# A change to a kernel

A Trainium2 kernel in raw Bass for eight cores. Each change is traced through the code before it is run; then its result is given, and at the end why.

## The inputs

From the reference program:

~~~python
kernel_name = 'mk_xattn_seq_d4_seqx_r4_e7bea6'
~~~

The reference program's inputs, by name, type and shape, before any split over the cores:

~~~text
x: float32 [8, 112, 256]
ctx_1024: float32 [8, 375, 256]
L0_xattn_sa_wq: float32 [256, 256]
L0_xattn_sa_bq: float32 [256]
L0_xattn_sa_wk: float32 [256, 256]
L0_xattn_sa_bk: float32 [256]
L0_xattn_sa_wv: float32 [256, 256]
L0_xattn_sa_bv: float32 [256]
L0_xattn_sa_wo: float32 [256, 256]
L0_xattn_sa_bo: float32 [256]
L0_xattn_ca_wq: float32 [256, 256]
L0_xattn_ca_bq: float32 [256]
L0_xattn_ca_wk: float32 [256, 256]
L0_xattn_ca_bk: float32 [256]
L0_xattn_ca_wv: float32 [256, 256]
L0_xattn_ca_bv: float32 [256]
L0_xattn_ca_wo: float32 [256, 256]
L0_xattn_ca_bo: float32 [256]
L0_xattn_ln1_g: float32 [256]
L0_xattn_ln1_b: float32 [256]
L0_xattn_ln2_g: float32 [256]
L0_xattn_ln2_b: float32 [256]
L0_xattn_ln3_g: float32 [256]
L0_xattn_ln3_b: float32 [256]
L0_xattn_router_w: float32 [256, 8]
L0_xattn_router_b: float32 [8]
L0_xattn_e_w1: float32 [8, 256, 1024]
L0_xattn_e_b1: float32 [8, 1024]
L0_xattn_e_w2: float32 [8, 1024, 256]
L0_xattn_e_b2: float32 [8, 256]
L1_xattn_ln1_g: float32 [256]
L1_xattn_ln1_b: float32 [256]
L1_xattn_ln2_g: float32 [256]
L1_xattn_ln2_b: float32 [256]
L1_xattn_ln3_g: float32 [256]
L1_xattn_ln3_b: float32 [256]
L1_xattn_a1_wq: float32 [256, 256]
L1_xattn_a1_wk: float32 [256, 256]
L1_xattn_a1_wv: float32 [256, 256]
L1_xattn_a1_wo: float32 [256, 256]
L1_xattn_a1_bo: float32 [256]
L1_xattn_a2_wq: float32 [256, 256]
L1_xattn_a2_wk: float32 [256, 256]
L1_xattn_a2_wv: float32 [256, 256]
L1_xattn_a2_wo: float32 [256, 256]
L1_xattn_a2_bo: float32 [256]
L1_xattn_ff_w1: float32 [256, 2048]
L1_xattn_ff_b1: float32 [2048]
L1_xattn_ff_w2: float32 [1024, 256]
L1_xattn_ff_b2: float32 [256]
L1_xattn_d_q1: float32 [1]
L1_xattn_d_k1: float32 [1]
L1_xattn_d_v1: float32 [1]
L1_xattn_d_w1: float32 [1]
L1_xattn_d_q2: float32 [1]
L1_xattn_d_k2: float32 [1]
L1_xattn_d_v2: float32 [1]
L1_xattn_d_w2: float32 [1]
L2_xattn_ln_g: float32 [256]
L2_xattn_ln_b: float32 [256]
L2_xattn_wq: float32 [256, 1024]
L2_xattn_bq: float32 [1024]
L2_xattn_wkv: float32 [256, 2048]
L2_xattn_bkv: float32 [2048]
L2_xattn_wo: float32 [1024, 256]
L2_xattn_bo: float32 [256]
L3_xattn_ln1_g: float32 [256]
L3_xattn_ln1_b: float32 [256]
L3_xattn_attn_qkv_w: float32 [768, 256]
L3_xattn_attn_qkv_b: float32 [768]
L3_xattn_attn_proj_w: float32 [256, 256]
L3_xattn_attn_proj_b: float32 [256]
L3_xattn_ln2_g: float32 [256]
L3_xattn_ln2_b: float32 [256]
L3_xattn_q_w: float32 [256, 256]
L3_xattn_q_b: float32 [256]
L3_xattn_k_w: float32 [256, 256]
L3_xattn_k_b: float32 [256]
L3_xattn_v_w: float32 [256, 256]
L3_xattn_v_b: float32 [256]
L3_xattn_ca_proj_w: float32 [256, 256]
L3_xattn_ca_proj_b: float32 [256]
L3_xattn_ln3_g: float32 [256]
L3_xattn_ln3_b: float32 [256]
L3_xattn_fc_w: float32 [1024, 256]
L3_xattn_fc_b: float32 [1024]
L3_xattn_proj_w: float32 [256, 1024]
L3_xattn_proj_b: float32 [256]
~~~

## The kernel

This version passes the check below. Parts that the changes do not touch are left out, as marked.

~~~python
from contextlib import ExitStack
import concourse.bass as bass
from concourse import mybir
F32 = mybir.dt.float32
BF16 = mybir.dt.bfloat16
F16 = mybir.dt.float16
U32 = mybir.dt.uint32
ALU = mybir.AluOpType
ACT = mybir.ActivationFunctionType
AX = mybir.AxisListType
NCORES = 8
T, D, M = 112, 256, 375
H = 16
HD, HD2 = D // H, 64
HT = 8
KT = D // 128
C, MC = 3, M // 3
E, FF = 8, 1024
FT = FF // 128
NG, GM = 2, FT // 2
MAGIC = 1.5 * 2.0 ** 23
EPS = 1e-5
NRING = 4
NP = 5
NT = 3
SLOTS = 4
HOME = [0, 1, 2, 3, "ff", "attn", 0, 1]
SLOT = KT * FF + FT * D
COLS = {}
# ... lines 30 to 44 left out
NCOL = sum(n for _, n in COLS.values())
ROWS = {name: i for i, name in enumerate([
# ... lines 47 to 49 left out
NROW = len(ROWS)
WEIGHTS = {
# ... lines 52 to 62 left out
    def __init__(self, name, kind, pre=None, res=None, quant=None, causal=False, cross=False, replace=False, **w):
        self.name, self.kind, self.pre, self.res = name, kind, pre, res
        self.quant, self.causal, self.cross, self.replace, self.w = quant, causal, cross, replace, w
        self.wide = kind == "wide"
        self.hd = HD2 if self.wide else HD
        self.per = 1 if cross else 4
        self.slots = H // self.per
        self.keys = M if cross else T
        self.chunk, self.chunks = (MC, C) if cross else (T, 1)
        self.halves = 2
# ... lines 73 to 78 left out
ROUTE = Layer("route", "route", pre=("L0_xattn_ln2_g", "L0_xattn_ln2_b"), replace=True)
L0LN = Layer("L0ln", "norm", pre=("L0_xattn_ln3_g", "L0_xattn_ln3_b"))
# ... lines 81 to 93 left out
L3CA = Layer("L3ca", "attn", pre=("L3_xattn_ln2_g", "L3_xattn_ln2_b"), res="L3_xattn_ca_proj_b", cross=True,
             q=("L3_xattn_q_w", 0), k=("L3_xattn_k_w", 0), v=("L3_xattn_v_w", 0), o=("L3_xattn_ca_proj_w", 0),
             bq=("L3_xattn_q_b", 0), bk=("L3_xattn_k_b", 0), bv=("L3_xattn_v_b", 0))
L3FF = Layer("L3ff", "gelu", pre=("L3_xattn_ln3_g", "L3_xattn_ln3_b"), res="L3_xattn_proj_b",
             w1=("L3_xattn_fc_w", 0), w2=("L3_xattn_proj_w", 0), b1=("L3_xattn_fc_b", 0))
LAYERS = [L0SA, L0CA, ROUTE, L0LN, L1A1, L1A2, L1FF, L2AT, L3SA, L3CA, L3FF]
BEFORE = {L.name: LAYERS[i - 1] for i, L in enumerate(LAYERS) if i}
SELF_ORDER = {
    "plain": "k0 q0 k1 s0 mx0 q1 s1 mx1 ex0 ex1 v s2 mx2 ve tp0 s3 mx3 rs0 te0 ex2 | tp1 av0 te1 ex3 | tp2 av1 te2 fin0 rs1 |"
             " tp3 av2 te3 tro0 | av3 |",
    "wide": "q0 q1 s0 mx0 q2 s1 mx1 ex0 q3 ex1 s2 mx2 tp0 s3 mx3 rs0 te0 ex2 | tp1 av0 te1 ex3 | tp2 av1 te2 fin0 rs1 |"
            " tp3 av2 te3 tro0 | av3 wh |",
    "quant": "k0 q0 v s0 mx0 s1 mx1 ve ex0 k1 q1 rc0 ex1 s2 mx2 sp0 rc1 s3 mx3 tp0 ex2 sp1 te0 | ex3 rc2 tp1 av0 sp2 te1 |"
             " rc3 tp2 av1 sp3 te2 fin0 | tp3 av2 te3 tro0 | av3 |",
}
def attention_steps(L, gap=(), after=(), fill=()):
    fill = list(fill)
# ... lines 111 to 131 left out
    else:
        for part in SELF_ORDER["wide" if L.wide else "quant" if L.quant else "plain"].split("|"):
            for word in part.split():
                kind = word.rstrip("0123456789")
                out.append((kind, L) + ((int(word[len(kind):]),) if len(kind) < len(word) else ()))
            out += fill.pop(0) if fill else []
    return out + [x for f in fill for x in f] + [("fin", L, 1), ("tro", L, 1)] + ([] if L.cross or L.wide else [("wh", L)]) + [("wo", L)]
def hidden_steps(L, gap=(), after=(), fill=()):
    fill = list(fill)
    out = [("ln", L)] + list(gap) + [("trx", L, 0), ("trx", L, 1), ("xb", L)] + list(after)
    for m in range(FT + 2):
        if m < FT:
            out += [("fg", L, m), ("fa", L, m)] if L.kind == "geglu" else [("fa", L, m)]
        if m >= 2:
            out.append(("f2", L, m - 2))
        if fill:
            out += fill.pop(0)
    return out + [("fx", L)]
def expert_steps(fill):
    out, groups = [], [(e, g) for e in range(E) for g in range(NG)]
    for i in range(len(groups) + 1):
# ... lines 153 to 163 left out
def context(L):
    keys = [[("kc", L, mt), ("kce", L, mt)] for mt in range(KT)]
    values = [[("vc", L, c), ("vce", L, c)] for c in range(C)]
    return keys, values
# ... lines 168 to 190 left out
RING = {"trx", "ctr", "q", "k", "v", "kc", "vc", "k2", "v2", "s", "tro", "wo", "fg", "fa", "eh", "bt", "rt1", "rt2", "rt3"}
EMPTIED_BY = {"v": "ve", "kc": "kce", "vc": "vce", "k2": "k2e", "v2": "v2e", "s": "ex"}
class Plan:
    def __init__(self):
        self.steps = network_steps()
        self.ring = self.order(lambda k, L: k in RING)
        self.slot = self.order(lambda k, L: k == "s")
        self.norm = self.order(lambda k, L: k in ("ln", "cl"))
        self.normed = self.order(lambda k, L: k == "ln")
        self.xb = self.order(lambda k, L: k == "xb")
        self.part = self.order(lambda k, L: k == "v2e" or k in ("ve", "kce", "vce") and not L.quant or k == "q" and L.cross and not L.quant)
        self.int = self.order(lambda k, L: k in ("q", "k", "ve", "kce", "vce") and bool(L.quant))
        self.raw_mask = self.order(lambda k, L: k == "k" and bool(L.quant))
        self.masked_q = self.order(lambda k, L: k == "qm")
        self.summed = self.order(lambda k, L: k == "rc")
        self.quant_max = self.order(lambda k, L: k == "mx" and bool(L.quant))
# ... lines 207 to 209 left out
                by = ("dve", "act") if not st[1].cross else ("act",)
                for eng in by:
                    counts[eng] += 1
                self.scaled[st[1].name, st[2]] = {eng: counts[eng] for eng in by}
        self.tp_act = self.order(lambda k, L: k == "te" and not L.quant)
        self.fin = self.order(lambda k, L: k == "fin")
        self.inverse = self.order(lambda k, L: k == "rs")
        self.y = self.order(lambda k, L: k in ("ew", "fx"))
        self.gate = self.order(lambda k, L: k == "fg")
    def order(self, wanted):
        out = {}
        for st in self.steps:
            if wanted(st[0], st[1]):
                out[self.key(st)] = len(out)
        return out
    @staticmethod
    def key(st):
        return (st[0], st[1].name if st[1] else "moe") + st[2:]
D_NAMES = ["L1_xattn_d_q1", "L1_xattn_d_k1", "L1_xattn_d_v1", "L1_xattn_d_w1",
           "L1_xattn_d_q2", "L1_xattn_d_k2", "L1_xattn_d_v2", "L1_xattn_d_w2"]
def network(nc, t, out):
    plan = Plan()
    steps, key_of = plan.steps, plan.key
    with ExitStack() as ctx:
        def sb(name, shape, dt=F32):
            return ctx.enter_context(nc.sbuf_tensor(name, shape, dt))
        def sem(name):
            return ctx.enter_context(nc.semaphore(name))
        def bank(name, dt=F32):
            return ctx.enter_context(nc.psum_tensor(name, [128, 512 if dt == F32 else 1024], dt))
        ident, ident16, identh = sb("ident", [128, 128]), sb("ident16", [128, 128], BF16), sb("identh", [128, 128], F16)
# ... lines 241 to 251 left out
        def col(name, i=0, n=1):
            return cols[:, COLS[name][0] + i:COLS[name][0] + i + n]
        def row(name):
            return rows[:, ROWS[name], :]
# ... lines 256 to 262 left out
        def span(buf, at, k, n):
            return buf[:, at:at + k * n].rearrange("p (k n) -> p k n", k=k)
# ... lines 265 to 277 left out
        LATE = [(2, L1_ATTN), (3, ["L2_xattn_wkv"]), ("ff", ["L1_xattn_ff_w1", "L1_xattn_ff_w2"]),
# ... lines 279 to 284 left out
                k, n = WEIGHTS[name][0] // 128, WEIGHTS[name][1]
                weight[name] = span(buf, at, k, n)
                at += k * n
        w_in = {name: sem("in_" + name) for name in weight}
        expert_in = [sem(f"expert_in{e}") for e in range(E)]
        x, xb, xn = sb("x", [T, D]), sb("xb", [T, D]), sb("xn", [T, D])
        hT = sb("hT", [128, KT, T])
        cT, ctok, cnT = sb("cT", [128, KT, M]), sb("ctok", [T, D]), sb("cnT", [128, KT, T])
        stats, mv, nrm = sb("stats", [T, 2, 6]), sb("mv", [T, 2, 2]), sb("nrm", [T, 2, 2])
        qT = sb("qT", [128, 8, T])
        qS = sb("q_split", [128, KT, 2, T], F16)
        qI = sb("q_int", [128, KT, T], BF16)
        raw = sb("raw", [128, 2, M])
# ... lines 298 to 307 left out
        P = sb("P", [128, NP, 4 * T])
        w2_low = sb("w2_low", [128, FT * D], F16)
        PT = sb("P_turned", [128, NT, 2 * 4 * T + 16], F16)
        PTI = PT[:].bitcast(BF16)
# ... lines 312 to 314 left out
        OT = sb("OT", [128, 8, T])
        hid = sb("hid", [128, 2, FT, T])
# ... lines 317 to 329 left out
        ring = [bank(f"ring{i}") for i in range(NRING)]
        TP = [bank(f"turned{i}") for i in range(2)]
        O = [bank(f"attn_out{i}") for i in range(2)]
        Y = O
        s = {n: sem(n) for n in [
            "ident_in", "cols_in", "half_in", "x_in", "ctx_in", "ctok_in", "rows_in", "route_in", "tables_done", "rows_done", "pad_done",
            "ring_full", "xb_done", "pool_chain", "dve_chain", "act_chain", "stat_done", "rstd_done", "xn_done", "ctok_normed",
            "part_done", "clipped", "int_done", "int_act", "q_masked", "max_done", "rq_done", "rc_done", "whole_max", "scaled_dve",
            "scaled_act", "tp_done", "tp_hi", "turned", "av_done",
            "inverse_done", "fin_done", "y_full", "y_free", "hid_split", "w2_high", "w2_split", "b1_high", "b1_split", "gate_full", "rt_max", "rt_exp", "rt_gap", "rt_w", "comb_done", "stored"]}
        ring_free = [sem(f"ring_free{i}") for i in range(NRING)]
        def ring_bank(key):
            return ring[plan.ring[key] % NRING]
        def ring_mark(key):
            return ring_free[plan.ring[key] % NRING]
        def wait_full(eng, key):
            eng.wait_ge(s["ring_full"], plan.ring[key] + 1)
        def wait_emptied(eng, key):
            u = plan.ring[key]
            eng.wait_ge(ring_free[u % NRING], u // NRING + 1)
        def wait_bank(eng, key):
            u = plan.ring[key]
            if u >= NRING:
                eng.wait_ge(ring_free[u % NRING], u // NRING)
        def wait_x(eng, L):
            if L is L0SA:
                eng.wait_ge(s["x_in"], 16)
            elif L is L0LN:
                eng.wait_ge(s["y_free"], plan.y["ew", "moe", E - 1] + 1)
            else:
                B = BEFORE[L.name]
                if B is L0LN:
                    eng.wait_ge(s["xn_done"], plan.normed["ln", B.name] + 1)
                elif "o" in B.w:
                    wait_emptied(eng, ("wo", B.name))
                else:
                    eng.wait_ge(s["y_free"], plan.y["fx", B.name] + 1)
        def wait_hT(eng, L, kind="trx"):
            for kt in range(KT):
                wait_emptied(eng, (kind, L.name, kt))
        def wait_weight(eng, w):
            eng.wait_ge(w_in[w[0]], 16)
        def wait_turned(eng, j):
            eng.wait_ge(s["turned"], j + 1)
        def wait_scaled(eng, L, n):
            for by, count in plan.scaled[L.name, n].items():
                eng.wait_ge(s["scaled_" + by], count)
        def wtile(w, kt, c0, n):
            return weight[w[0]][:, kt, w[1] + c0:w[1] + c0 + n]
        def parity(L):
            return LAYERS.index(L) % 2
        by_slot = {j: k for k, j in plan.slot.items()}
        def slot_before(j, back):
            return by_slot[j - back]
        layer_of = {L.name: L for L in LAYERS}
        def inv_delta(L, which):
            i = 4 * (L.quant - 1) + "qkvw".index(which)
            return dinv[:, i:i + 1]
        def raw_slot(key):
            return plan.int[key] % 2
        def wait_raw(eng, key):
            eng.wait_ge(s["int_done"], plan.int[key] - 1)
            done = sum(before[0] == "k" and v < plan.int[key] - 1 for before, v in plan.int.items())
            if done:
                eng.wait_ge(s["int_act"], done)
        def quant_source(st):
            kind, L = st[0], st[1]
            ringkey = ({"ve": "v", "kce": "kc", "vce": "vc"}.get(kind, kind), L.name) + st[2:]
            p, n = {"q": (128, T), "k": (128, T), "ve": (T, D), "kce": (128, M), "vce": (MC, D)}[kind]
            return ringkey, p, n, kind[0]
        def scores_in(L, n):
            return L.per * L.keys
        def load(sp, name):
            sp.dma_start(weight[name], t[name].rearrange("(k p) n -> p k n", p=128)).then_inc(w_in[name], 16)
        def load_expert(sp, e):
            for name, place in zip(("L0_xattn_e_w1", "L0_xattn_e_w2"), expert[e]):
                sp.dma_start(place, t[name][e].rearrange("(k p) n -> p k n", p=128)).then_inc(expert_in[e], 16)
        with nc.Block() as block:
            @block.sync
            def _(sp):
# ... lines 410 to 426 left out
                load(sp, "L0_xattn_router_w")
                sp.dma_start(ctok[:], t["ctx_1024"][0:T, :]).then_inc(s["ctok_in"], 16)
                sp.dma_start(iota[:], t["iota"]).then_inc(s["route_in"], 16)
                sp.dma_start(rb_row[:], t["L0_xattn_router_b"].rearrange("(o e) -> o e", o=1).to_broadcast([T, E])
# ... lines 431 to 436 left out
                for name in ("L3_xattn_k_w", "L3_xattn_v_w"):
                    load(sp, name)
                wait_full(sp, ("wo", "L0ca"))
                load_expert(sp, HOME.index("attn"))
                for e in range(SLOTS + 2, E):
                    sp.wait_ge(s["y_full"], plan.y["ew", "moe", HOME.index(HOME[e])] + 1)
                    load_expert(sp, e)
                for place, names in LATE:
                    last_use = E - 1 - HOME[::-1].index(place)
                    sp.wait_ge(s["y_full"], plan.y["ew", "moe", last_use] + 1)
                    for name in names:
                        load(sp, name)
                sp.wait_ge(s["y_free"], plan.y["fx", "L3ff"] + 1)
                sp.dma_start(out, x[:]).then_inc(s["stored"], 16)
                sp.wait_ge(s["stored"], 16)
            @block.tensor
            def _(pe):
                pe.wait_ge(s["ident_in"], 16)
                for st in steps:
                    kind, L, a, key = st[0], st[1], st[2:], key_of(st)
# ... lines 457 to 459 left out
                    if kind in ("trx", "ctr"):
                        src = ctok if kind == "ctr" else xn if L.pre else x
                        if kind == "ctr":
                            pe.wait_ge(s["ctok_normed"], 1)
                        elif L.pre:
                            pe.wait_ge(s["xn_done"], plan.normed["ln", L.name] + 1)
                        else:
                            wait_x(pe, L)
                        kt, = a
                        pe.transpose(to[:, 0:T], src[:, kt * 128:(kt + 1) * 128], ident[0:T, 0:T]).then_inc(s["ring_full"], 1)
                    elif kind in ("q", "k", "k2", "fg", "fa"):
                        m, = a
                        src = cnT if kind == "k2" else hT
                        w = L.w["w1" if kind[0] == "f" else kind[0]]
                        c0 = m * 128 + (FF if kind == "fg" else 0)
                        wait_weight(pe, w)
                        for i in range(2 if kind == "q" and L.wide else 1):
                            c = c0 + (m + i) * 128 if kind == "q" and L.wide else c0
                            for kt in range(KT):
                                wait_emptied(pe, ("ctr" if kind == "k2" else "trx", L.name, kt))
                                last = pe.matmul(to[:, i * T:(i + 1) * T], wtile(w, kt, c, 128), src[:, kt, :], start=kt == 0, stop=kt == KT - 1)
                        last.then_inc(s["ring_full"], 1)
                    elif kind in ("v", "v2"):
                        src, c0, n = (cnT, a[0] * D, D) if kind == "v2" else (hT, 0, D)
                        wait_weight(pe, L.w["v"])
                        for kt in range(KT):
                            wait_emptied(pe, ("ctr" if kind == "v2" else "trx", L.name, kt))
                            last = pe.matmul(to[0:T, 0:n], src[:, kt, :], wtile(L.w["v"], kt, c0, n),
                                             start=kt == 0, stop=kt == KT - 1)
                        last.then_inc(s["ring_full"], 1)
                    elif kind == "kc":
                        pe.wait_ge(s["ctx_in"], 16)
# ... lines 492 to 597 left out
                    elif kind == "tro":
                        half, = a
                        nk = 4 if L.wide else 1
                        pe.wait_ge(s["fin_done"], plan.fin["fin", L.name, half] + 1)
                        for i in range(nk):
                            last = pe.transpose(to[:, i * T:(i + 1) * T], Osb[:, half, i * 128:(i + 1) * 128], ident[0:T, 0:T])
                        last.then_inc(s["ring_full"], 1)
                    elif kind in ("wh", "wo"):
                        nk = 8 if L.wide else KT
                        key = ("wo", L.name)
                        half, to = int(kind == "wo"), ring_bank(key)
                        if kind == "wh":
                            wait_bank(pe, key)
                            wait_weight(pe, L.w["o"])
                        wait_emptied(pe, ("tro", L.name, half))
                        for kt in range(half * nk // 2, (half + 1) * nk // 2):
                            last = pe.matmul(to[0:T, 0:D], OT[:, kt, :], wtile(L.w["o"], kt, 0, D), start=kt == 0, stop=kt == nk - 1)
                        if half:
                            last.then_inc(s["ring_full"], 1)
                    elif kind == "f2":
                        m, = a
                        wait_emptied(pe, ("fa", L.name, m))
                        wait_weight(pe, L.w["w2"])
                        last = pe.matmul(Y[0][0:T, 0:D], hid[:, 0, m, :], wtile(L.w["w2"], m, 0, D), start=m == 0, stop=m == FT - 1)
                        if m == FT - 1:
                            last.then_inc(s["y_full"], 1)
                    elif kind == "eh":
                        e, g = a
                        at = e * FT + g * GM
                        pe.wait_ge(s["b1_split"], 1)
                        pe.matmul(to[:, 0:GM * T].rearrange("p (m n) -> p m n", m=GM), b1_parts[:],
                                  tile_rows[:, at:at + GM].unsqueeze(2).to_broadcast([128, GM, T]), start=True, stop=False)
                        pe.wait_ge(expert_in[e], 32)
                        wait_hT(pe, ROUTE)
                        for i in range(GM):
                            m = g * GM + i
                            for kt in range(KT):
                                last = pe.matmul(to[:, i * T:(i + 1) * T], expert[e][0][:, kt, m * 128:(m + 1) * 128],
                                                 hT[:, kt, :], start=False, stop=i == GM - 1 and kt == KT - 1)
                        last.then_inc(s["ring_full"], 1)
                    elif kind == "ey":
                        e, g = a
                        pe.wait_ge(s["hid_split"], e * NG + g + 1)
                        if g == 0 and e >= 2:
                            pe.wait_ge(s["y_free"], plan.y["ew", "moe", e - 2] + 1)
                        pe.wait_ge(s["w2_split"], e * NG + g + 1)
                        for m in range(g * GM, (g + 1) * GM):
# ... lines 645 to 652 left out
                    elif kind == "rt1":
                        wait_hT(pe, L)
                        wait_weight(pe, ("L0_xattn_router_w", 0))
                        for kt in range(KT):
                            last = pe.matmul(to[0:T, 0:E], hT[:, kt, :], router_w[:, kt, :], start=kt == 0, stop=kt == KT - 1)
                        last.then_inc(s["ring_full"], 1)
                    elif kind == "rt2":
                        pe.wait_ge(s["comb_done"], 1)
                        pe.transpose(to[0:E, 0:T], comb[:], ident[0:T, 0:T]).then_inc(s["ring_full"], 1)
                    elif kind == "rt3":
                        wait_emptied(pe, ("rt2", L.name))
                        pe.wait_ge(s["route_in"], 80)
                        pe.matmul(to[0:T, 0:D], cbT, eb2[:], start=True, stop=True).then_inc(s["ring_full"], 1)
            @block.scalar
            def _(act):
                act.wait_ge(s["pad_done"], 1)
                act.activation(touched[:], neghalf[:], ACT.Exp)
                for st in steps:
                    kind, L, a, key = st[0], st[1], st[2:], key_of(st)
                    if kind in RING and kind not in EMPTIED_BY:
                        frm = ring_bank(key)
                    if kind == "cols":
                        act.wait_ge(s["cols_in"], 16)
                    elif kind == "tables":
                        act.wait_ge(s["tables_done"], 1)
                    elif kind in ("ve", "kce", "vce") and L.quant:
                        ringkey, p, n, which = quant_source(st)
                        i = raw_slot(key)
                        wait_full(act, ringkey)
                        if plan.int[key] >= 2:
                            wait_raw(act, key)
                        act.activation(raw[0:p, i, 0:n], ring_bank(ringkey)[0:p, 0:n], ACT.Copy, bias=MAGIC,
                                       scale=inv_delta(L, which)[0:p]).then_inc(ring_mark(ringkey), 1)
                    elif kind == "k" and L.quant:
                        mt, = a
# ... lines 688 to 794 left out
                    elif kind == "rt2":
                        wait_full(act, key)
                        act.activation(cbT, frm[0:E, 0:T], ACT.Copy).then_inc(ring_mark(key), 1)
            @block.gpsimd
            def _(pool):
                chain = [0]
                def link(ins):
                    chain[0] += 1
                    ins.then_inc(s["pool_chain"], 1)
                    pool.wait_ge(s["pool_chain"], chain[0])
                pool.wait_ge(s["rows_in"], 16)
                link(pool.tensor_tensor(row("L0_xattn_ln1_b"), row("L0_xattn_ln1_b"), row("L0_xattn_ca_bo"), ALU.add))
                pool.wait_ge(s["pad_done"], 1)
                for st in steps:
                    kind, L, a, key = st[0], st[1], st[2:], key_of(st)
                    if kind == "cols":
                        pool.wait_ge(s["cols_in"], 16)
                    elif kind == "tables":
                        pool.wait_ge(s["tables_done"], 1)
                    elif kind == "xb" and L.replace:
                        pool.wait_ge(s["xn_done"], plan.normed["ln", L.name] + 1)
                        link(pool.tensor_tensor(xb[:], xn[:], row(L.pre[0]), ALU.mult))
                        pool.tensor_tensor(xb[:], xb[:], row(L.pre[1]), ALU.add).then_inc(s["xb_done"], 1)
                    elif kind == "xb":
                        if L.pre:
                            pool.wait_ge(s["xn_done"], plan.normed["ln", L.name] + 1)
                        else:
                            wait_x(pool, L)
                        pool.tensor_tensor(xb[:], x[:], row(L.res), ALU.add).then_inc(s["xb_done"], 1)
                    elif kind in ("ln", "cl"):
                        i = plan.norm[key]
                        pool.wait_ge(s["stat_done"], i + 1)
                        slot = kind == "cl"
                        pool.tensor_tensor(nrm[:, slot, 1:2], nrm[:, slot, 0:1], neghalf[0:T, :], ALU.pow).then_inc(s["rstd_done"], 1)
                    elif kind == "mx" and L.quant:
                        n, = a
                        j = plan.slot["s", L.name, n]
                        pool.wait_ge(s["whole_max"], plan.quant_max[key] + 1)
                        if j >= 4:
                            wait_emptied(pool, slot_before(j, 4))
                        pool.tensor_scalar(negm[:, j % 4, 0:L.per], negmax[:, j % 4, 0:L.per],
                                           dmul[0:T, 2 * (L.quant - 1):2 * L.quant - 1], None, ALU.mult).then_inc(s["max_done"], 1)
                    elif kind == "rc":
                        n, = a
                        j = plan.slot["s", L.name, n]
                        pool.wait_ge(s["rc_done"], plan.summed[key] + 1)
                        if plan.summed[key] >= 4:
                            before = slot_before(j, 4)
                            wait_scaled(pool, layer_of[before[1]], before[2])
                        pool.tensor_scalar(rq[:, j % 4, 0:L.per], rsum[:, j % 4, 0:L.per], inv_delta(L, "w")[0:T], None, ALU.mult
                                           ).then_inc(s["rq_done"], 1)
            @block.vector
            def _(dve):
                chain = [0]
                def link(ins):
                    chain[0] += 1
                    ins.then_inc(s["dve_chain"], 1)
                    dve.wait_ge(s["dve_chain"], chain[0])
                dve.memset(neghalf[:], -0.5)
                dve.memset(PT[:], 0.0).then_inc(s["pad_done"], 1)
                for st in steps:
# ... lines 856 to 860 left out
                    elif kind == "tables":
# ... lines 862 to 867 left out
                        at = COLS[L2AT.w["bk"][0]][0] + L2AT.w["bk"][1]
                        dve.tensor_tensor(wide_bias[:], cols[:, at:at + 8].unsqueeze(2).to_broadcast([128, 8, 2]),
                                          wide_masks.unsqueeze(1).to_broadcast([128, 8, 2]), ALU.mult)
                        dve.tensor_scalar(magic_masked[:], masks, -MAGIC, None, ALU.mult).then_inc(s["tables_done"], 1)
                    elif kind in ("ln", "cl"):
                        i, slot = plan.norm[key], kind == "cl"
                        src, dst = (ctok, ctok) if slot else (x, xn)
                        if slot:
                            dve.wait_ge(s["ctok_in"], 16)
                        else:
                            wait_x(dve, L)
                        link(dve.bn_stats(stats[:, slot, :], src[:]))
                        link(dve.bn_aggr(mv[:, slot, :], stats[:, slot, :]))
                        r = nrm[:, slot, :]
                        dve.tensor_scalar(r[:, 0:1], mv[:, slot, 1:2], EPS, None, ALU.add).then_inc(s["stat_done"], 1)
                        if slot:
                            continue
                        if L is L0LN:
                            dve.wait_ge(s["rows_in"], 16)
                            link(dve.scalar_tensor_tensor(xn[:], src[:], mv[:, slot, 0:1], row(L.pre[0]), ALU.subtract, ALU.mult))
                        dve.wait_ge(s["rstd_done"], i + 1)
                        if L is L0LN:
                            dve.scalar_tensor_tensor(x[:], xn[:], r[:, 1:2], row(L.pre[1]), ALU.mult, ALU.add).then_inc(s["xn_done"], 1)
                        else:
                            dve.tensor_scalar(dst[:], src[:], mv[:, slot, 0:1], r[:, 1:2], ALU.subtract, ALU.mult
                                              ).then_inc(s["xn_done"], 1)
                    elif kind == "cln":
                        i = plan.norm["cl", L.name]
                        dve.wait_ge(s["rstd_done"], i + 1)
                        dve.tensor_scalar(ctok[:], ctok[:], mv[:, 1, 0:1], nrm[:, 1, 1:2], ALU.subtract, ALU.mult
                                          ).then_inc(s["ctok_normed"], 1)
                    elif kind in ("trx", "ctr"):
                        kt, = a
                        wait_full(dve, key)
                        dst = (cnT if kind == "ctr" else hT)[:, kt, :]
                        if L.pre:
                            ins = dve.tensor_scalar(dst, frm[:, 0:T], col(L.pre[0], kt), col(L.pre[1], kt), ALU.mult, ALU.add)
                        else:
                            ins = dve.tensor_copy(dst, frm[:, 0:T])
                        ins.then_inc(ring_mark(key), 1)
                    elif kind in ("q", "k", "ve", "kce", "vce") and L.quant:
                        ringkey, p, n, which = quant_source(st)
                        r = raw[0:p, raw_slot(key), 0:n]
                        if kind in ("q", "k"):
# ... lines 912 to 914 left out
                            dve.tensor_scalar(r, ring_bank(ringkey)[0:p, 0:n], inv_delta(L, which)[0:p], MAGIC, ALU.mult, ALU.add
                                              ).then_inc(ring_mark(ringkey), 1)
                        wait_emptied(dve, ringkey)
                        dve.tensor_scalar(r, r, MAGIC - 128.0, MAGIC + 127.0, ALU.max, ALU.min).then_inc(s["clipped"], 1)
# ... lines 919 to 1034 left out
                    elif kind == "fin":
# ... lines 1036 to 1045 left out
                        else:
                            dve.wait_ge(s["inverse_done"], plan.inverse["rs", L.name, half] + 1)
                            dve.wait_ge(s["av_done"], last_slot + 1)
                            ins = dve.tensor_tensor(Osb[:, half, 0:w].rearrange("p (h d) -> p h d", h=nh),
                                                    src.rearrange("p (h d) -> p h d", h=nh),
                                                    rout[:, hs].unsqueeze(2).to_broadcast([T, nh, L.hd]), ALU.mult)
                        ins.then_inc(s["fin_done"], 1)
                    elif kind == "tro":
                        half, = a
# ... lines 1055 to 1061 left out
                                ins = dve.tensor_scalar(OT[:, half, :], frm[:, 0:T], bias, None, ALU.add)
                            else:
                                ins = dve.tensor_tensor(dst, src, bias.unsqueeze(2).to_broadcast([128, nk, T]), ALU.add)
                        else:
                            ins = dve.tensor_copy(dst, src)
                        ins.then_inc(ring_mark(key), 1)
                    elif kind == "wo":
                        wait_full(dve, key)
                        dve.wait_ge(s["xb_done"], plan.xb["xb", L.name] + 1)
                        dve.tensor_tensor(x[:], frm[0:T, 0:D], xb[:], ALU.add).then_inc(ring_mark(key), 1)
                    elif kind == "fx":
                        dve.wait_ge(s["y_full"], plan.y[key] + 1)
                        dve.wait_ge(s["xb_done"], plan.xb["xb", L.name] + 1)
                        dve.tensor_tensor(x[:], Y[0][0:T, 0:D], xb[:], ALU.add).then_inc(s["y_free"], 1)
                    elif kind == "fa" and L.kind == "geglu":
                        m, = a
                        wait_full(dve, key)
                        wait_emptied(dve, ("fg", L.name, m))
                        dve.scalar_tensor_tensor(hid[:, 0, m, :], frm[:, 0:T], col(L.w["b1"][0], m), gate[:, m % 2, :],
                                                 ALU.add, ALU.mult).then_inc(ring_mark(key), 1)
                    elif kind == "ws":
                        e, g = a
                        ms = slice(g * GM, (g + 1) * GM)
                        dve.wait_ge(s["w2_high"], e * NG + g + 1)
                        dve.tensor_tensor(w2_halves[e % 2][1][:, ms, :], expert[e][1][:, ms, :], w2_halves[e % 2][0][:, ms, :],
                                         ALU.subtract).then_inc(s["w2_split"], 1)
                    elif kind == "bt":
                        dve.wait_ge(s["b1_high"], 1)
                        dve.wait_ge(s["half_in"], 16 * 3)
                        dve.tensor_tensor(b1_parts[64:128, :], frm[64:128, 0:128], b1_parts[64:128, :], ALU.subtract
                                          ).then_inc(ring_mark(key), 1)
                        dve.tensor_tensor(tile_rows[:], identh[:, 0:64], identh[:, 64:128], ALU.add).then_inc(s["b1_split"], 1)
                    elif kind == "eh":
                        e, g = a
# ... lines 1096 to 1139 left out
_NAMES = ["L0_xattn_e_w1", "L0_xattn_e_w2", "L0_xattn_e_b2", "L0_xattn_router_b"]
def kernel(**inputs):
# ... lines 1142 to 1153 left out
    arrays["causal16"] = _np.tile(_np.where(_np.tri(T) > 0, 0.0, -1e30), (1, 4)).astype(bf16)
    arrays["iota"] = _np.tile(_np.arange(E, dtype=_np.float32), (T, 1))
    masks = (_np.arange(128)[:, None] // HD == _np.arange(HT)).astype(_np.float32)
    wide = (_np.arange(128)[:, None] // HD2 == _np.arange(2)).astype(_np.float32)
# ... lines 1158 to 1172 left out
    for name, a in list(arrays.items()) + list(per_core.items()):
# ... lines 1174 to 1177 left out
        aps[name] = nc.dram_tensor(f"in_{name}_dram", one.shape, mybir.dt.from_np(one.dtype), kind="ExternalInput").ap()
    out = nc.dram_tensor("out_dram", (T, D), F32, kind="ExternalOutput").ap()
# ... lines 1180 to 1183 left out
~~~

## The check

Each version is built for the chip and then run in the instruction-level simulator with its race detector on. The run must end, and the outputs must be finite and agree with the reference within bounds. A version can fail by a data race, a semaphore race, a deadlock, NaN or inf, wrong values, a read of memory that it has not written, or a refusal by the build. The simulator fills memory that was never written with NaN and refuses most reads of bytes that still belong to an earlier tile. The race detector takes semaphore waits and drains, with what follows from them, as order. Queue order serves between TensorE's matmuls and transposes, except in the row-tile case below; on another engine it does not order a compute instruction's write after an earlier compute instruction's read, whatever the distance. It also counts as data races, when nothing orders them, two engines on one PSUM bank and 32-partition quadrant, reads included; two matmuls from different row tiles of one tiling mode into one bank and quadrant; and two Pool instructions in which different Q7 cores both read or both write the same 16 partitions, the cores being counted from each operand's start partition. A wait on an engine's compute instruction covers its earlier compute instructions. Most reads of SBUF or PSUM bytes last written under another tensor's name are refused, padding included.

## Change 1, to the kernel above

~~~diff
--- before.py
+++ after.py
@@ -97,6 +97,7 @@
 L3FF = Layer("L3ff", "gelu", pre=("L3_xattn_ln3_g", "L3_xattn_ln3_b"), res="L3_xattn_proj_b",
              w1=("L3_xattn_fc_w", 0), w2=("L3_xattn_proj_w", 0), b1=("L3_xattn_fc_b", 0))
 LAYERS = [L0SA, L0CA, ROUTE, L0LN, L1A1, L1A2, L1FF, L2AT, L3SA, L3CA, L3FF]
+REPLACED = [LAYERS[i - 1] for i, L in enumerate(LAYERS) if L.replace]
 BEFORE = {L.name: LAYERS[i - 1] for i, L in enumerate(LAYERS) if i}
 SELF_ORDER = {
     "plain": "k0 q0 k1 s0 mx0 q1 s1 mx1 ex0 ex1 v s2 mx2 ve tp0 s3 mx3 rs0 te0 ex2 | tp1 av0 te1 ex3 | tp2 av1 te2 fin0 rs1 |"
@@ -135,11 +136,14 @@
                 kind = word.rstrip("0123456789")
                 out.append((kind, L) + ((int(word[len(kind):]),) if len(kind) < len(word) else ()))
             out += fill.pop(0) if fill else []
-    return out + [x for f in fill for x in f] + [("fin", L, 1), ("tro", L, 1)] + ([] if L.cross or L.wide else [("wh", L)]) + [("wo", L)]
+    out += [x for f in fill for x in f] + [("rx", L)] + ([] if L.cross or L.wide else [("wh", L)])
+    return out + [("fin", L, 1), ("tro", L, 1), ("wo", L)]
 def hidden_steps(L, gap=(), after=(), fill=()):
     fill = list(fill)
     out = [("ln", L)] + list(gap) + [("trx", L, 0), ("trx", L, 1), ("xb", L)] + list(after)
     for m in range(FT + 2):
+        if m == 2:
+            out.append(("rx", L))
         if m < FT:
             out += [("fg", L, m), ("fa", L, m)] if L.kind == "geglu" else [("fa", L, m)]
         if m >= 2:
@@ -197,6 +201,7 @@
         self.slot = self.order(lambda k, L: k == "s")
         self.norm = self.order(lambda k, L: k in ("ln", "cl"))
         self.normed = self.order(lambda k, L: k == "ln")
+        self.whole = self.order(lambda k, L: k == "xb" and L.replace)
         self.xb = self.order(lambda k, L: k == "xb")
         self.part = self.order(lambda k, L: k == "v2e" or k in ("ve", "kce", "vce") and not L.quant or k == "q" and L.cross and not L.quant)
         self.int = self.order(lambda k, L: k in ("q", "k", "ve", "kce", "vce") and bool(L.quant))
@@ -213,6 +218,7 @@
                 self.scaled[st[1].name, st[2]] = {eng: counts[eng] for eng in by}
         self.tp_act = self.order(lambda k, L: k == "te" and not L.quant)
         self.fin = self.order(lambda k, L: k == "fin")
+        self.copied = self.order(lambda k, L: k in ("wo", "fx") and L not in REPLACED)
         self.inverse = self.order(lambda k, L: k == "rs")
         self.y = self.order(lambda k, L: k in ("ew", "fx"))
         self.gate = self.order(lambda k, L: k == "fg")
@@ -288,6 +294,7 @@
         w_in = {name: sem("in_" + name) for name in weight}
         expert_in = [sem(f"expert_in{e}") for e in range(E)]
         x, xb, xn = sb("x", [T, D]), sb("xb", [T, D]), sb("xn", [T, D])
+        diag = sb("diag", [T, T])
         hT = sb("hT", [128, KT, T])
         cT, ctok, cnT = sb("cT", [128, KT, M]), sb("ctok", [T, D]), sb("cnT", [128, KT, T])
         stats, mv, nrm = sb("stats", [T, 2, 6]), sb("mv", [T, 2, 2]), sb("nrm", [T, 2, 2])
@@ -333,7 +340,7 @@
         Y = O
         s = {n: sem(n) for n in [
             "ident_in", "cols_in", "half_in", "x_in", "ctx_in", "ctok_in", "rows_in", "route_in", "tables_done", "rows_done", "pad_done",
-            "ring_full", "xb_done", "pool_chain", "dve_chain", "act_chain", "stat_done", "rstd_done", "xn_done", "ctok_normed",
+            "ring_full", "xb_done", "pool_chain", "dve_chain", "act_chain", "stat_done", "x_copied", "rstd_done", "xn_done", "xn_whole", "ctok_normed",
             "part_done", "clipped", "int_done", "int_act", "q_masked", "max_done", "rq_done", "rc_done", "whole_max", "scaled_dve",
             "scaled_act", "tp_done", "tp_hi", "turned", "av_done",
             "inverse_done", "fin_done", "y_full", "y_free", "hid_split", "w2_high", "w2_split", "b1_high", "b1_split", "gate_full", "rt_max", "rt_exp", "rt_gap", "rt_w", "comb_done", "stored"]}
@@ -352,18 +359,29 @@
             if u >= NRING:
                 eng.wait_ge(ring_free[u % NRING], u // NRING)
         def wait_x(eng, L):
+            B = BEFORE.get(L.name)
             if L is L0SA:
                 eng.wait_ge(s["x_in"], 16)
             elif L is L0LN:
                 eng.wait_ge(s["y_free"], plan.y["ew", "moe", E - 1] + 1)
+            elif B is L0LN:
+                eng.wait_ge(s["xn_done"], plan.normed["ln", B.name] + 1)
+            elif "o" in B.w:
+                wait_full(eng, ("wo", B.name))
             else:
-                B = BEFORE[L.name]
-                if B is L0LN:
-                    eng.wait_ge(s["xn_done"], plan.normed["ln", B.name] + 1)
-                elif "o" in B.w:
-                    wait_emptied(eng, ("wo", B.name))
-                else:
-                    eng.wait_ge(s["y_free"], plan.y["fx", B.name] + 1)
+                eng.wait_ge(s["y_full"], plan.y["fx", B.name] + 1)
+        def x_of(L):
+            B = BEFORE.get(L.name)
+            if B in (None, ROUTE, L0LN):
+                return x[:]
+            return (ring_bank(("wo", B.name)) if "o" in B.w else Y[0])[0:T, 0:D]
+        def wait_copied(eng, B):
+            eng.wait_ge(s["x_copied"], plan.copied["wo" if "o" in B.w else "fx", B.name] + 1)
+        def x_mark(L):
+            B = BEFORE[L.name]
+            if B in (ROUTE, L0LN):
+                return None
+            return ring_mark(("wo", B.name)) if "o" in B.w else s["y_free"]
         def wait_hT(eng, L, kind="trx"):
             for kt in range(KT):
                 wait_emptied(eng, (kind, L.name, kt))
@@ -447,6 +465,7 @@
                     for name in names:
                         load(sp, name)
                 sp.wait_ge(s["y_free"], plan.y["fx", "L3ff"] + 1)
+                wait_copied(sp, L3FF)
                 sp.dma_start(out, x[:]).then_inc(s["stored"], 16)
                 sp.wait_ge(s["stored"], 16)
             @block.tensor
@@ -466,7 +485,21 @@
                         else:
                             wait_x(pe, L)
                         kt, = a
-                        pe.transpose(to[:, 0:T], src[:, kt * 128:(kt + 1) * 128], ident[0:T, 0:T]).then_inc(s["ring_full"], 1)
+                        if kind == "trx" and L.pre:
+                            pe.matmul(to[:, 0:T], xn[:, kt * 128:(kt + 1) * 128], diag[:], start=True, stop=True
+                                      ).then_inc(s["ring_full"], 1)
+                        else:
+                            pe.transpose(to[:, 0:T], src[:, kt * 128:(kt + 1) * 128], ident[0:T, 0:T]).then_inc(s["ring_full"], 1)
+                    elif kind == "rx":
+                        pe.wait_ge(s["xb_done"], plan.xb["xb", L.name] + 1)
+                        if "o" in L.w:
+                            key = ("wo", L.name)
+                            opens = not (L.cross or L.wide)
+                            if opens:
+                                wait_bank(pe, key)
+                            pe.matmul(ring_bank(key)[0:T, 0:D], ident[0:T, 0:T], xb[:], start=opens, stop=False)
+                        else:
+                            pe.matmul(Y[0][0:T, 0:D], ident[0:T, 0:T], xb[:], start=True, stop=False)
                     elif kind in ("q", "k", "k2", "fg", "fa"):
                         m, = a
                         src = cnT if kind == "k2" else hT
@@ -611,14 +644,15 @@
                             wait_weight(pe, L.w["o"])
                         wait_emptied(pe, ("tro", L.name, half))
                         for kt in range(half * nk // 2, (half + 1) * nk // 2):
-                            last = pe.matmul(to[0:T, 0:D], OT[:, kt, :], wtile(L.w["o"], kt, 0, D), start=kt == 0, stop=kt == nk - 1)
+                            last = pe.matmul(to[0:T, 0:D], OT[:, kt, :], wtile(L.w["o"], kt, 0, D),
+                                             start=kt == 0 and (L.cross or L.wide), stop=kt == nk - 1)
                         if half:
                             last.then_inc(s["ring_full"], 1)
                     elif kind == "f2":
                         m, = a
                         wait_emptied(pe, ("fa", L.name, m))
                         wait_weight(pe, L.w["w2"])
-                        last = pe.matmul(Y[0][0:T, 0:D], hid[:, 0, m, :], wtile(L.w["w2"], m, 0, D), start=m == 0, stop=m == FT - 1)
+                        last = pe.matmul(Y[0][0:T, 0:D], hid[:, 0, m, :], wtile(L.w["w2"], m, 0, D), start=False, stop=m == FT - 1)
                         if m == FT - 1:
                             last.then_inc(s["y_full"], 1)
                     elif kind == "eh":
@@ -675,6 +709,17 @@
                         act.wait_ge(s["cols_in"], 16)
                     elif kind == "tables":
                         act.wait_ge(s["tables_done"], 1)
+                    elif kind == "trx" and L.pre and a[0] == 1:
+                        wait_full(act, key)
+                        act.activation(hT[:, 1, :], frm[:, 0:T], ACT.Identity, bias=col(L.pre[1], 1), scale=col(L.pre[0], 1)
+                                       ).then_inc(ring_mark(key), 1)
+                    elif kind == "wo" and L not in REPLACED:
+                        wait_full(act, key)
+                        act.activation(x[:], frm[0:T, 0:D], ACT.Copy).then_inc(s["x_copied"], 1)
+                    elif kind == "fx":
+                        act.wait_ge(s["y_full"], plan.y[key] + 1)
+                        cs = slice(D // 2, D) if L is L3FF else slice(0, D)
+                        act.activation(x[:, cs], Y[0][0:T, cs], ACT.Copy).then_inc(s["x_copied"], 1)
                     elif kind in ("ve", "kce", "vce") and L.quant:
                         ringkey, p, n, which = quant_source(st)
                         i = raw_slot(key)
@@ -812,12 +857,14 @@
                     elif kind == "tables":
                         pool.wait_ge(s["tables_done"], 1)
                     elif kind == "xb" and L.replace:
-                        pool.wait_ge(s["xn_done"], plan.normed["ln", L.name] + 1)
-                        link(pool.tensor_tensor(xb[:], xn[:], row(L.pre[0]), ALU.mult))
+                        pool.wait_ge(s["xn_whole"], plan.whole["xb", L.name] + 1)
+                        link(pool.tensor_tensor(xb[:], xb[:], row(L.pre[0]), ALU.mult))
                         pool.tensor_tensor(xb[:], xb[:], row(L.pre[1]), ALU.add).then_inc(s["xb_done"], 1)
                     elif kind == "xb":
                         if L.pre:
                             pool.wait_ge(s["xn_done"], plan.normed["ln", L.name] + 1)
+                            if x_mark(L):
+                                wait_copied(pool, BEFORE[L.name])
                         else:
                             wait_x(pool, L)
                         pool.tensor_tensor(xb[:], x[:], row(L.res), ALU.add).then_inc(s["xb_done"], 1)
@@ -871,26 +918,31 @@
                         dve.tensor_scalar(magic_masked[:], masks, -MAGIC, None, ALU.mult).then_inc(s["tables_done"], 1)
                     elif kind in ("ln", "cl"):
                         i, slot = plan.norm[key], kind == "cl"
-                        src, dst = (ctok, ctok) if slot else (x, xn)
                         if slot:
                             dve.wait_ge(s["ctok_in"], 16)
+                            src = ctok[:]
                         else:
                             wait_x(dve, L)
-                        link(dve.bn_stats(stats[:, slot, :], src[:]))
+                            src = x_of(L)
+                        link(dve.bn_stats(stats[:, slot, :], src))
                         link(dve.bn_aggr(mv[:, slot, :], stats[:, slot, :]))
-                        r = nrm[:, slot, :]
-                        dve.tensor_scalar(r[:, 0:1], mv[:, slot, 1:2], EPS, None, ALU.add).then_inc(s["stat_done"], 1)
+                        dve.tensor_scalar(nrm[:, slot, 0:1], mv[:, slot, 1:2], EPS, None, ALU.add).then_inc(s["stat_done"], 1)
                         if slot:
                             continue
+                        mean, rstd = mv[:, 0, 0:1], nrm[:, 0, 1:2]
                         if L is L0LN:
                             dve.wait_ge(s["rows_in"], 16)
-                            link(dve.scalar_tensor_tensor(xn[:], src[:], mv[:, slot, 0:1], row(L.pre[0]), ALU.subtract, ALU.mult))
+                            dve.scalar_tensor_tensor(xn[:], src, mean, row(L.pre[0]), ALU.subtract, ALU.mult)
+                            dve.wait_ge(s["rstd_done"], i + 1)
+                            dve.scalar_tensor_tensor(x[:], xn[:], rstd, row(L.pre[1]), ALU.mult, ALU.add).then_inc(s["xn_done"], 1)
+                            continue
+                        if x_mark(L) and BEFORE[L.name] not in REPLACED:
+                            wait_copied(dve, BEFORE[L.name])
+                        ins = dve.tensor_scalar(xn[:], src, mean, None, ALU.subtract)
+                        if x_mark(L):
+                            ins.then_inc(x_mark(L), 1)
                         dve.wait_ge(s["rstd_done"], i + 1)
-                        if L is L0LN:
-                            dve.scalar_tensor_tensor(x[:], xn[:], r[:, 1:2], row(L.pre[1]), ALU.mult, ALU.add).then_inc(s["xn_done"], 1)
-                        else:
-                            dve.tensor_scalar(dst[:], src[:], mv[:, slot, 0:1], r[:, 1:2], ALU.subtract, ALU.mult
-                                              ).then_inc(s["xn_done"], 1)
+                        dve.tensor_scalar(diag[:], ident[0:T, 0:T], rstd, None, ALU.mult).then_inc(s["xn_done"], 1)
                     elif kind == "cln":
                         i = plan.norm["cl", L.name]
                         dve.wait_ge(s["rstd_done"], i + 1)
@@ -898,6 +950,8 @@
                                           ).then_inc(s["ctok_normed"], 1)
                     elif kind in ("trx", "ctr"):
                         kt, = a
+                        if kind == "trx" and L.pre and kt == 1:
+                            continue
                         wait_full(dve, key)
                         dst = (cnT if kind == "ctr" else hT)[:, kt, :]
                         if L.pre:
@@ -1065,14 +1119,11 @@
                         else:
                             ins = dve.tensor_copy(dst, src)
                         ins.then_inc(ring_mark(key), 1)
-                    elif kind == "wo":
-                        wait_full(dve, key)
-                        dve.wait_ge(s["xb_done"], plan.xb["xb", L.name] + 1)
-                        dve.tensor_tensor(x[:], frm[0:T, 0:D], xb[:], ALU.add).then_inc(ring_mark(key), 1)
-                    elif kind == "fx":
+                    elif kind == "xb" and L.replace:
+                        dve.tensor_scalar(xb[:], xn[:], nrm[:, 0, 1:2], None, ALU.mult).then_inc(s["xn_whole"], 1)
+                    elif kind == "fx" and L is L3FF:
                         dve.wait_ge(s["y_full"], plan.y[key] + 1)
-                        dve.wait_ge(s["xb_done"], plan.xb["xb", L.name] + 1)
-                        dve.tensor_tensor(x[:], Y[0][0:T, 0:D], xb[:], ALU.add).then_inc(s["y_free"], 1)
+                        dve.tensor_copy(x[:, 0:D // 2], Y[0][0:T, 0:D // 2]).then_inc(s["y_free"], 1)
                     elif kind == "fa" and L.kind == "geglu":
                         m, = a
                         wait_full(dve, key)
~~~

### Trace

1. The diff, in order.
- `REPLACED` becomes `[L0SA, L0CA]`, the layers before L0CA and ROUTE.
- `attention_steps` gains an `rx` step and moves `wh` ahead of `fin`1/`tro`1. `hidden_steps` gains `rx` at m == 2.
- `Plan` gains `whole` and `copied`.
- New tensor `diag` [112,112] F32. New semaphores `x_copied` and `xn_whole`.
- `wait_x` now waits for full banks. `x_of`, `wait_copied` and `x_mark` are added.
- SP waits on `x_copied` before the store.
- PE: `trx` with `pre` becomes a matmul by `diag`, `rx` adds `xb` into the `wo` bank or `Y[0]`, and `wo`/`wh`/`f2` start flags change.
- ACT evacuates `trx` kt 1 and copies `wo`/`fx` banks to `x`.
- Pool: `xb` waits change.
- DVE: `ln` reads PSUM, writes `xn` and `diag`, and loses one `link`. `trx` 1 is skipped, `wo` is dropped, and `fx` is kept only for L3FF.

2. Space and operands. `diag` adds 448 bytes per partition, which is small. The matmul takes `xn[:, kt*128:...]` as stationary, [112,128], and `diag` as moving, [112,112]. The output is [128,112] = xn.T scaled per token, so the shapes agree. `x_of` gives DVE one PSUM tensor input of `[0:112, 0:256]` F32, which is legal. Both pointer scalars `mean` and `rstd` lie in SBUF.

3. Accumulation groups. For a plain self layer, `rx` has `start=True` with `wait_bank`. `wh` then runs kt 0 with `start=False`, and `wo` runs kt 1 with stop. The order rx, wh, wo holds in the appended list. For wide, `wh` is in `SELF_ORDER` ahead of the appended `rx`, and it opens the group with kt == 0. For cross, the position of `wh` is in left-out lines of `attention_steps` and is not guessed at. In hidden layers `rx` at m == 2 precedes `f2` 0 in the same trip, and `f2` has `start=False` for m 0..7. TensorE writes land in issue order. These sums close.

4. Does the ring bank of `wo` still get its release? The DVE `wo` block that incremented `ring_mark` is gone. Its replacement is `ins.then_inc(x_mark(L), 1)` on the next layer's `xn` subtraction. For L0CA after L0SA that is `ring_mark(("wo","L0sa"))`, one increment. For ROUTE after L0CA it is likewise one. For L2AT after L1FF it is `y_free`, one. For L3FF's own `fx` it is the DVE half copy, one. Each removed increment has a replacement, and no deadlock appears here.

5. Who touches the `wo` bank once it is full? Take L1A1 (it has `o`, and is not in `REPLACED`). For L1A1 ACT runs:
`wait_full(act, key)` then `act.activation(x[:], frm[0:T, 0:D], ACT.Copy).then_inc(s["x_copied"], 1)`.
DVE, at `ln` of L1A2, runs `wait_x(dve, L)`, which is now `wait_full(eng, ("wo", B.name))`. It then runs `link(dve.bn_stats(stats[:, slot, :], src))` with `src = ring_bank(("wo","L1a1"))[0:T, 0:D]`.
For L1A1 both are released by the same `ring_full` value. ACT and DVE both read the L1A1 `wo` bank on partitions 0..111, all four quadrants.

6. Does anything order those two reads? `wait_copied(dve, BEFORE[L.name])` stands after `bn_stats`, `bn_aggr` and the `stat_done` instruction. At the `ln` of L1A2 it orders only the later `xn` subtraction behind the ACT copy. On the ACT side nothing before the copy waits on `stat_done` or `dve_chain` of this `ln`. So for the L1A1 bank the `bn_stats` read and the ACT read have no path either way. The Trainium skill's PSUM page counts ScalarE-read with VectorE-read on one bank × quadrant as a collision, and the check counts it as a data race. The suspicion stands.

7. The same shape elsewhere. For L2AT after L1FF, ACT copies `Y[0]` after `y_full`, and DVE `bn_stats` reads `Y[0]` after the same `y_full`. At the end, L3FF's `fx` has ACT reading `Y[0][0:T, 128:256]` and DVE reading `Y[0][0:T, 0:128]`, both after the same `y_full`. Disjoint columns do not help, since the rule goes by bank and quadrant.

8. The lost `link` in L0LN. The old code was `link(dve.scalar_tensor_tensor(xn[:], ...))`. The new code issues it unlinked, then `dve.wait_ge(s["rstd_done"], i + 1)`, then `dve.scalar_tensor_tensor(x[:], xn[:], rstd, ...)`. Does `rstd_done` cover the first one? Pool raises it after `stat_done`, which comes from the `tensor_scalar` issued before the `xn` write. That wait covers, on DVE, this `tensor_scalar` and earlier ones only, so the `xn` write is not covered. The second instruction reads `xn` with no completion wait. It also writes `x`, which the first reads. The Trainium skill's VectorE page says the per-op DRAIN does not make a same-engine read-after-write safe. This is a second unordered pair, certain in code order.

9. The other DVE pair, `xb` with `replace`, reads `xn` and writes `xb`. Its `xn` was written by the same layer's subtraction, for L0CA and for ROUTE. `diag` follows it with `xn_done`, PE waits for that before `trx`, and DVE's `trx` 0 waits for that PE result. Provided `trx` 0 precedes `xb` in the L0CA and ROUTE steps, the read is covered; that part of the step order is left out.

10. `diag` reads `ident` on DVE. PE has `pe.wait_ge(s["ident_in"], 16)`, and any earlier DVE `wait_full` carries that. For the very first `ln` the decision would depend on left-out lines (L0SA's `pre`, DVE's `cols` step), so it is left open. For ACT's `trx` 1, `hT[:, 1]` is released through `ring_mark`, which `wait_hT` counts, so that handover closes.

11. The final store. SP waits on `y_free` (the DVE half) and on `x_copied` (the ACT half), so both halves of `x` are covered.

12. Weighing. Counts and group flags hold, so neither a hang nor wrong sums is indicated. The first fault met is ACT and DVE reading the L0SA `wo` bank after one common `ring_full`, unordered on any schedule. The L0LN `xn`/`x` pair is another fault, and `Y[0]` repeats the bank conflict. The forecast is a data race.

Verdict before the run: it fails with a data race (chance of passing: 3 in 100).

### Result

The version failed with a data race.

~~~text
RaceCondition: Single-core race (core 0)
READ(xn) without proper synchronization with prior op WRITE(xn) which is DVE instruction #187, but this READ is only synchronized with DVE instructions through #186.
Prior Instruction I-3711 : DVE TensorScalarPtr wait:S[rows_in]>=16 out=[dt.float32@xn_set:[[256, 112], [1, 256]]] in=[dt.float32@x_set:[[256, 112], [1, 256]], dt.float32@mv_set:[[4, 112], [1, 1]], dt.float32@rows_set+1536:[[3840, 112], [1, 256]]] op0=AluOpType.subtract reverse0=False op1=AluOpType.mult reverse1=False apply_transpose=False is_tensor_scalar_addr=False is_scalar_tensor_tensor=True is_tensor_tensor_scan=False negate_second_output=False 
Current Instruction I-3713 : DVE TensorScalarPtr wait:S[rstd_done]>=4 out=[dt.float32@x_set:[[256, 112], [1, 256]]] in=[dt.float32@xn_set:[[256, 112], [1, 256]], dt.float32@nrm_set+1:[[4, 112], [1, 1]], dt.float32@rows_set+1792:[[3840, 112], [1, 256]]] op0=AluOpType.mult reverse0=False op1=AluOpType.add reverse1=False apply_transpose=False is_tensor_scalar_addr=False is_scalar_tensor_tensor=True is_tensor_tensor_scan=False negate_second_output=False  update:S[xn_done]++1
~~~

## Trying a fix

Step 8 found it: I-3711 is DVE #187 writing `xn`; `rstd_done>=4` before I-3713 reaches only #186, the `stat_done` instruction. Restoring the dropped `link` supplies completion. The unordered ACT and DVE bank reads of steps 5 to 7, L1A1's bank among them, are mended with earlier `wait_copied` calls.

~~~diff
--- before.py
+++ after.py
@@ -925,4 +925,6 @@
                             wait_x(dve, L)
                             src = x_of(L)
+                            if x_mark(L) and BEFORE[L.name] not in REPLACED:
+                                wait_copied(dve, BEFORE[L.name])
                         link(dve.bn_stats(stats[:, slot, :], src))
                         link(dve.bn_aggr(mv[:, slot, :], stats[:, slot, :]))
@@ -933,10 +935,8 @@
                         if L is L0LN:
                             dve.wait_ge(s["rows_in"], 16)
-                            dve.scalar_tensor_tensor(xn[:], src, mean, row(L.pre[0]), ALU.subtract, ALU.mult)
+                            link(dve.scalar_tensor_tensor(xn[:], src, mean, row(L.pre[0]), ALU.subtract, ALU.mult))
                             dve.wait_ge(s["rstd_done"], i + 1)
                             dve.scalar_tensor_tensor(x[:], xn[:], rstd, row(L.pre[1]), ALU.mult, ALU.add).then_inc(s["xn_done"], 1)
                             continue
-                        if x_mark(L) and BEFORE[L.name] not in REPLACED:
-                            wait_copied(dve, BEFORE[L.name])
                         ins = dve.tensor_scalar(xn[:], src, mean, None, ALU.subtract)
                         if x_mark(L):
@@ -1124,4 +1124,5 @@
                     elif kind == "fx" and L is L3FF:
                         dve.wait_ge(s["y_full"], plan.y[key] + 1)
+                        wait_copied(dve, L)
                         dve.tensor_copy(x[:, 0:D // 2], Y[0][0:T, 0:D // 2]).then_inc(s["y_free"], 1)
                     elif kind == "fa" and L.kind == "geglu":
~~~

The link orders both the `xn` read and the `x` overwrite after #187. Its helper keeps the chain count itself. The earlier waits order every printed bank read of DVE after ACT's copy, and that copy needs nothing from the waiting DVE step, so no cycle arises. No space is added. The remaining risk is a later fault that the first stop hid, in the layers after L0LN or in left-out lines. Chance of passing: 83 in 100.

The patched version passed the check.

The run confirms that the patched version passes the check; it was not run on a chip. The link cures the `xn` fault. No run tested the moved waits alone. They give up the overlap of ACT's copy with `bn_stats` and of L3FF's two half copies. "every printed bank read of DVE after ACT's copy" is false: ROUTE's `ln` reads L0CA's bank and L0CA's `ln` reads L0SA's, which ACT never copies.

## Why change 1 failed

The deciding rule comes from the check and the message: a wait on an engine's compute instruction covers it and its earlier compute instructions, and DVE queue order does not cover this later read. Before change 1, `link(...)` around the first instruction made DVE wait for its completion.

The hazard is real on a chip as well. A semaphore wait for another result stands between, so timing may often hide it, but nothing guarantees it.

The trace in hindsight. Step 8 decided it and holds.

False: step 12, "The first fault met is ACT and DVE reading the L0SA `wo` bank"; the detector reported `xn` in L0LN, and ACT never copies L0SA's bank. Also, "unordered on any schedule" in the same step: L0SA is in `REPLACED`, so ACT does not read that bank and there is no pair to order.

Steps 5 to 7 (bank reads after L0LN) are neither confirmed nor refuted by the runs, but the first run passed L0CA's `ln` without a report, against step 12's L0SA bank. In the patched version DVE waits for `x_copied` before `bn_stats` on these banks and before L3FF's half copy, so its pass does not show whether those reads were races.

Steps 9 and 10 leaned on left-out lines. The patch does not touch the code they question, so the pass supports the order they left open, in the simulator only.

To carry over. When a change removes a chain wait between two DVE instructions of which the second reads what the first writes, check that a remaining wait or drain covers, directly or through another engine, the completion of the writer or of a later DVE instruction. A round trip through Pool started by the instruction before the writer does not cover it.
